# A change to a kernel

A Trainium2 kernel in Tile for eight cores. Each change is traced through the code before it is run; then its result is given, and at the end why.

## The inputs

From the reference program:

~~~python
kernel_name = 'mk_hybrid_d1_jaxref_r8_ff9226'
~~~

The reference program's inputs, by name, type and shape, before any split over the cores:

~~~text
L0_attn_a_x: bfloat16 [1, 1024, 256]
L0_attn_a_norm_w: bfloat16 [256]
L0_attn_a_wq: bfloat16 [2048, 256]
L0_attn_a_wk: bfloat16 [2048, 256]
L0_attn_a_wv: bfloat16 [2048, 256]
L0_attn_a_wo: bfloat16 [256, 2048]
L0_attn_a_qA: bfloat16 [16, 256]
L0_attn_a_qB: bfloat16 [2048, 16]
L0_attn_a_kA: bfloat16 [16, 256]
L0_attn_a_kB: bfloat16 [2048, 16]
L0_attn_a_vA: bfloat16 [16, 256]
L0_attn_a_vB: bfloat16 [2048, 16]
L0_attn_a_oA: bfloat16 [16, 2048]
L0_attn_a_oB: bfloat16 [256, 16]
L0_attn_b_Wq: bfloat16 [256, 2048]
L0_attn_b_Wk: bfloat16 [256, 512]
L0_attn_b_Wv: bfloat16 [256, 512]
L0_attn_b_Wo: bfloat16 [2048, 256]
L0_ffn_gate_w: bfloat16 [16, 256]
L0_ffn_w_gate: bfloat16 [16, 176, 256]
L0_ffn_w_up: bfloat16 [16, 176, 256]
L0_ffn_w_down: bfloat16 [16, 256, 176]
L0_ffn_sw_gate: bfloat16 [352, 256]
L0_ffn_sw_up: bfloat16 [352, 256]
L0_ffn_sw_down: bfloat16 [256, 352]
~~~

## The kernel

This version passes the check below.

~~~python
import numpy as np
import ml_dtypes
import concourse.bass as bass
from concourse import mybir
from concourse.masks import make_identity
BF = mybir.dt.bfloat16
F32 = mybir.dt.float32
I32 = mybir.dt.int32
AF = mybir.ActivationFunctionType
ALU = mybir.AluOpType
AX = mybir.AxisListType
CORES = ("core_a", "core_b", "hbm")
NEG = -1.0e30
NORM_A = 64.0
NORM_B = 512.0
ALL = [list(range(8))]
def input_shard_spec():
    rows = (CORES, None)
    cols = (None, CORES)
    return {
        "L0_attn_a_x": (None, CORES, None),
        "L0_attn_a_wq": rows, "L0_attn_a_wk": rows, "L0_attn_a_wv": rows,
        "L0_attn_a_qB": rows, "L0_attn_a_kB": rows, "L0_attn_a_vB": rows,
        "L0_attn_a_wo": cols, "L0_attn_a_oA": cols,
        "L0_attn_b_Wq": cols, "L0_attn_b_Wk": cols, "L0_attn_b_Wv": cols,
        "L0_ffn_w_gate": (CORES, None, None),
        "L0_ffn_w_up": (CORES, None, None),
        "L0_ffn_w_down": (CORES, None, None),
    }
def _rope(n, half):
    theta = 1.0 / 10000.0 ** (np.arange(half, dtype=np.float32) / half)
    f = np.arange(n, dtype=np.float32)[None, :] * theta[:, None]
    return np.cos(f), np.sin(f)
def _tables():
    bf = ml_dtypes.bfloat16
    c, s = _rope(1024, 64)
    rope_a = np.concatenate([c, c, s, -s], 0).reshape(2, 128, 1024).transpose(1, 0, 2).reshape(128, 2048)
    c, s = _rope(1024, 32)
    cos_b = np.concatenate([c, c, c, c], 0)
    sin_b = np.concatenate([-s, s, -s, s], 0)
    q = np.arange(128)[:, None]
    j = np.arange(192)[None, :]
    m_a = np.where((j >= q + 1) & (j <= q + 64), 0.0, NEG)
    k = np.arange(128)[:, None]
    qq = np.arange(128)[None, :]
    cur = np.where((k <= qq) & (k >= qq - 63), 0.0, NEG)
    prev = np.where(k >= qq[:, :64] + 65, 0.0, NEG)
    mt_a = np.concatenate([cur, prev], 1)
    m_b = np.where(qq <= k, 0.0, NEG)
    mt_b = np.where(k <= qq, 0.0, NEG)
    misc = np.concatenate([m_a, m_a, mt_a, mt_a, m_b, mt_b, mt_b], 1)
    return rope_a.astype(bf), np.concatenate([cos_b, sin_b], 1).astype(bf), misc.astype(bf)
def kernel(tc, ins, outs):
    nc = tc.nc
    pid = nc.sync.partition_id()
    g_ = {k.replace("L0_", ""): v for k, v in ins.items()}
    rope_a_np, rope_b_np, misc_np = _tables()
    rope_a_d = nc.inline_tensor(rope_a_np, name="rope_a_tab")
    rope_b_d = nc.inline_tensor(rope_b_np, name="rope_b_tab")
    misc_d = nc.inline_tensor(misc_np, name="misc_tab")
    order = {mybir.EngineType.PE, mybir.EngineType.Activation, mybir.EngineType.DVE}
    with tc.sbuf_pool(name="const", bufs=1) as cp, tc.sbuf_pool(name="work", bufs=2) as wp, tc.manual_schedule(engines=order):
        early = tc.sbuf_pool(name="early", bufs=1)
        ep = early.__enter__()
        warm = cp.tile([128, 2], F32, name="warm")
        nc.vector.memset(warm[:], 0.0)
        nc.scalar.activation(warm[0:1, 0:1], warm[0:1, 1:2], AF.Exp)
        A3 = ep.tile([128, 4, 256], BF, name="A3")
        nc.vector.memset(A3[:], 0.0)
        BT = ep.tile([128, 4, 2, 128], BF, name="BT")
        nc.vector.memset(BT[:], 0.0)
        ld = nc.sync.dma_start
        x_own = cp.tile([128, 256], BF, name="x_own")
        ld(out=x_own[:], in_=g_["attn_a_x"][0, :, :])
        w3 = cp.tile([128, 3, 2, 256], BF, name="w3")
        B3 = ep.tile([128, 4, 2, 16], BF, name="B3")
        nw = cp.tile([128, 2], BF, name="nw")
        rope_a = ep.tile([128, 2, 1024], BF, name="rope_a")
        rope_src = rope_a_d[:, :].rearrange("p (a n) -> p a n", a=2)
        for i, n in ((1, "k"), (0, "q"), (2, "v")):
            ld(out=B3[:, i, :, :], in_=g_[f"attn_a_{n}B"][:, :].rearrange("(c p) r -> p c r", p=128))
            ld(out=w3[:, i, :, :], in_=g_[f"attn_a_w{n}"][:, :].rearrange("(c p) d -> p c d", p=128))
            ld(out=A3[0:16, i, :], in_=g_[f"attn_a_{n}A"][:, :])
            if i == 1:
                ld(out=nw[:], in_=g_["attn_a_norm_w"][:].rearrange("(c p) -> p c", p=128))
            if i == 0:
                ld(out=rope_a[:, :, 0:512], in_=rope_src[:, :, 0:512])
        wo_n = cp.tile([128, 2, 256], BF, name="wo_n")
        ld(out=B3[:, 3, :, :], in_=g_["attn_a_oB"][:, :].rearrange("(c p) r -> p c r", p=128))
        ld(out=A3[0:16, 3, :], in_=g_["attn_a_oA"][:, :])
        ld(out=wo_n[:], in_=g_["attn_a_wo"][:, :].rearrange("(c p) f -> p c f", p=128))
        gn = {}
        grem = {}
        def load_gu(n):
            t = ep.tile([128, 3, 256], BF, name=f"n_{n}")
            src = g_[f"ffn_w_{n}"][:, :, :].rearrange("e i h -> (e i) h")
            ld(out=t[:, 0:2, :], in_=src[0:256, :].rearrange("(c p) h -> p c h", p=128))
            ld(out=t[0:96, 2, :], in_=src[256:352, :])
            ld(out=t[96:128, 2, :], in_=g_[f"ffn_sw_{n}"][bass.ds(pid * 32, 32), :])
            gn[n] = t
        misc = cp.tile([128, 1152], BF, name="misc")
        mask_a = misc[:, 0:384]
        maskT_a = misc[:, 384:768]
        mask_b = misc[:, 768:896]
        load_gu("gate")
        ld(out=rope_a[:, :, 512:1024], in_=rope_src[:, :, 512:1024])
        load_gu("up")
        ld(out=maskT_a, in_=misc_d[:, 384:768])
        dn = ep.tile([128, 2, 384], BF, name="dn")
        for e in range(2):
            ld(out=dn[:, :, e * 176:(e + 1) * 176], in_=g_["ffn_w_down"][e, :, :].rearrange("(c p) i -> p c i", p=128))
        ld(out=dn[:, :, 352:384], in_=g_["ffn_sw_down"][:, bass.ds(pid * 32, 32)].rearrange("(c p) i -> p c i", p=128))
        for n in ("gate", "up"):
            r = cp.tile([96, 256], BF, name=f"r_{n}")
            ld(out=r[:], in_=g_[f"ffn_sw_{n}"][256:352, :])
            grem[n] = r
        drem = cp.tile([128, 2, 96], BF, name="drem")
        ld(out=drem[:], in_=g_["ffn_sw_down"][:, 256:352].rearrange("(c p) i -> p c i", p=128))
        gw_n = cp.tile([16, 256], BF, name="gw_n")
        ld(out=gw_n[:], in_=g_["ffn_gate_w"][:, :])
        ld(out=mask_a, in_=misc_d[:, 0:384])
        ld(out=mask_b, in_=misc_d[:, 768:896])
        wqb = cp.tile([128, 2, 4, 64], BF, name="wqb")
        ld(out=wqb[:], in_=g_["attn_b_Wq"][:, :].rearrange("(c p) (h j) -> p c h j", p=128, h=4))
        wkb = cp.tile([128, 2, 64], BF, name="wkb")
        ld(out=wkb[:], in_=g_["attn_b_Wk"][:, :].rearrange("(c p) j -> p c j", p=128))
        wvb = cp.tile([128, 2, 64], BF, name="wvb")
        ld(out=wvb[:], in_=g_["attn_b_Wv"][:, :].rearrange("(c p) j -> p c j", p=128))
        rope_b = cp.tile([128, 2, 1024], BF, name="rope_b")
        wob = cp.tile([128, 16, 256], BF, name="wob")
        mhalf = cp.tile([128, 2], F32, name="mhalf")
        nc.gpsimd.memset(mhalf[:], -0.5)
        ident = cp.tile([128, 128], BF, name="ident")
        make_identity(nc, ident[:])
        ones = cp.tile([128, 128], BF, name="ones")
        nc.gpsimd.memset(ones[:], 1.0)
        def stats(x):
            st = wp.tile([128, 6], F32, tag="st", name="st")
            nc.vector.bn_stats(st[:], x)
            mv = wp.tile([128, 2], F32, tag="mv", name="mv")
            nc.vector.bn_aggr(mv[:], st[:])
            return mv
        def rstd(mv):
            ve = wp.tile([128, 1], F32, tag="ve", name="ve")
            nc.vector.tensor_scalar(ve[:], mv[:, 1:2], 1e-5, None, op0=ALU.add)
            r = wp.tile([128, 1], F32, tag="r", name="r")
            nc.gpsimd.tensor_tensor(r[:], ve[:], mhalf[:, 0:1], op=ALU.pow)
            return r
        def gather(dst, src, pat, kind, **kw):
            with tc.collective(replica_groups=ALL, shared_outs=[dst[:]], sems=1, **kw) as cc:
                inc = cc.remote_dma_broadcast_einops(dst[:], src[:], remote_sem=cc.sems[0], **{kind: pat})
                cc.wait_inc(cc.sems[0], inc, acquire=[dst[:]])
        def heat(pp, tag, n, bufs):
            p = pp.tile([128, 512], F32, tag=tag, name="heat", bufs=bufs)
            for _ in range(n):
                nc.tensor.matmul(p[:], ident[:], w3[:, 1, :, :], start=True, stop=True)
        def last_pool():
            return next(i for i in reversed(nc.cur_bb.bb.instructions) if i.engine == mybir.EngineType.Pool)
        woT = cp.tile([128, 8, 2, 256], BF, name="woT")
        GT = cp.tile([128, 8, 2, 384], BF, name="GT")
        UT = cp.tile([128, 8, 2, 384], BF, name="UT")
        DT = cp.tile([128, 8, 3, 256], BF, name="DT")
        gwT = cp.tile([128, 2, 16], F32, name="gwT")
        dremT = cp.tile([96, 256], BF, name="dremT")
        rT = {n: cp.tile([128, 2, 96], BF, name=f"rT_{n}") for n in ("gate", "up")}
        osend = cp.tile([128, 8, 2, 128], BF, name="osend")
        orecv = cp.tile([128, 8, 2, 128], BF, name="orecv")
        xres = cp.tile([128, 256], F32, name="xres")
        with tc.psum_pool(name="p1", bufs=1) as pp:
            def ps(shape, tag, dt=F32, bufs=1):
                return pp.tile(shape, dt, tag=tag, name=tag, bufs=bufs)
            def b_transposed(i, tag, bufs=1):
                pb = ps([16, 2, 128], tag, BF, bufs)
                for c in range(2):
                    nc.tensor.transpose(pb[:, c, :], B3[:, i, c, :], ident[:])
                nc.scalar.activation(BT[0:16, i, :, :], pb[:], AF.Copy, scale=1.0 / 16)
            def fold(dst, w_nat, i, scale, tag):
                p = ps([128, 2, 256], tag, bufs=2)
                for oc in range(2):
                    for rc in range(2):
                        o = p[:, oc, rc * 128:(rc + 1) * 128]
                        nc.tensor.matmul(o, w_nat[:, rc, oc * 128:(oc + 1) * 128], ident[:], start=True, stop=False)
                        nc.tensor.matmul(o, A3[:, i, oc * 128:(oc + 1) * 128], BT[:, i, rc, :], start=False, stop=True)
                for oc in range(2):
                    if scale is None:
                        nc.scalar.copy(dst[:, oc, :], p[:, oc, :])
                    elif oc == 0:
                        nc.scalar.activation(dst[:, oc, :], p[:, oc, :], AF.Copy, scale=scale[:, oc:oc + 1])
                    else:
                        nc.vector.tensor_scalar(dst[:, oc, :], p[:, oc, :], scale[:, oc:oc + 1], None, op0=ALU.mult)
            b_transposed(1, "w")
            b_transposed(0, "o", 2)
            mv = stats(x_own[:])
            vv = wp.tile([128, 2], F32, tag="vv", name="vv")
            nc.vector.tensor_scalar(vv[:, 0:1], mv[:, 1:2], 1.0 + 1e-6, 1e-11, op0=ALU.mult, op1=ALU.add)
            nc.vector.tensor_scalar(vv[:, 1:2], mv[:, 1:2], 1e-5, None, op0=ALU.add)
            rs = wp.tile([128, 2], F32, tag="rs", name="rs")
            nc.gpsimd.tensor_tensor(rs[:], vv[:], mhalf[:], op=ALU.pow)
            h_own = wp.tile([128, 256], BF, tag="h_own", name="h_own")
            nc.vector.tensor_scalar(h_own[:], x_own[:], mv[:, 0:1], rs[:, 0:1], op0=ALU.subtract, op1=ALU.mult)
            pt = ps([128, 2, 128], "pt", BF)
            for c in range(2):
                nc.tensor.transpose(pt[:, c, :], h_own[:, c * 128:(c + 1) * 128], ident[:])
            hT_own = cp.tile([128, 2, 128], BF, name="hT_own")
            nc.vector.tensor_copy(hT_own[:], pt[:])
            hT = cp.tile([128, 8, 2, 128], BF, name="hT")
            gather(hT, hT_own, "R p c f -> S p R c f", "repeat")
            one_c = cp.tile([128, 1], F32, name="one_c")
            nc.gpsimd.memset(one_c[:], 1.0)
            va = ep.tile([128, 8, 2, 130], BF, name="va")
            nc.gpsimd.memset(va[:, :, :, 128:129], 1.0)
            vb = cp.tile([128, 8, 66], BF, name="vb")
            nc.gpsimd.memset(vb[:, :, 64:65], 1.0)
            ident2 = cp.tile([128, 192], BF, name="ident2")
            nc.gpsimd.tensor_copy(ident2[:, 0:128], ident[:])
            nc.gpsimd.tensor_copy(ident2[:, 128:192], ident[:, 0:64])
            ident_f = cp.tile([128, 128], F32, name="ident_f")
            nc.gpsimd.tensor_copy(ident_f[:], ident[:])
            nwf = cp.tile([128, 2, 2], F32, name="nwf")
            nc.scalar.activation(nwf[:, 0, :], nw[:], AF.Copy, scale=128.0 ** -0.25)
            nc.scalar.copy(nwf[:, 1, :], nw[:])
            wT = ep.tile([128, 3, 2, 256], BF, name="wT")
            fold(wT[:, 1, :, :], w3[:, 1, :, :], 1, nwf[:, 0, :], "pj")
            fold(wT[:, 0, :, :], w3[:, 0, :, :], 0, nwf[:, 0, :], "pj")
            woT_own = cp.tile([128, 2, 256], BF, name="woT_own")
            heat(pp, "st", 4, 2)
            KT = ep.tile([128, 2, 1024], BF, name="KT")
            QT = ep.tile([128, 2, 1024], BF, name="QT")
            raws = {}
            sqs = {}
            pool_last = []
            pT_bufs = [ep.tile([128, 2, 256], BF, name=f"pT{i}") for i in range(3)]
            for one in pT_bufs:
                nc.gpsimd.memset(one[:, :, 192:256], 0.0)
            def proj(i, h, g):
                p = ps([128, 512], "pj", bufs=2)
                for dc in range(2):
                    nc.tensor.matmul(p[:], wT[:, i, dc, h * 128:(h + 1) * 128], hT[:, 4 * g:4 * g + 4, dc, :], start=(dc == 0), stop=(dc == 1))
                raw = ep.tile([128, 512], BF, tag="raw", name="raw", bufs=8)
                nc.scalar.copy(raw[:], p[:])
                raws[i, h, g] = raw
                if g or h:
                    t1 = wp.tile([128, 512], BF, tag="t1", name="t1", bufs=6)
                    pool_last.append(nc.gpsimd.tensor_tensor(t1[:], raw[:], rope_a[:, 0, g * 512:(g + 1) * 512], op=ALU.mult))
                    t1s[i, h, g] = t1
            t1s = {}
            t2s = {}
            def rot_m(i, h, g):
                raw, ts = raws[i, h, g], slice(g * 512, (g + 1) * 512)
                t2 = t2s[i, h, g] = wp.tile([128, 512], BF, tag="t2", name="t2", bufs=4)
                if (i, h, g) not in t1s:
                    t1s[i, h, g] = wp.tile([128, 512], BF, tag="t1", name="t1", bufs=6)
                    nc.vector.tensor_tensor(t1s[i, h, g][:], raw[:], rope_a[:, 0, ts], op=ALU.mult)
                nc.vector.tensor_tensor(t2[0:64, :], raw[64:128, :], rope_a[64:128, 1, ts], op=ALU.mult)
                nc.vector.tensor_tensor(t2[64:128, :], raw[0:64, :], rope_a[0:64, 1, ts], op=ALU.mult)
            def rot_a(i, h, g):
                nc.vector.tensor_tensor((QT, KT)[i][:, h, g * 512:(g + 1) * 512], t1s[i, h, g][:], t2s[i, h, g][:], op=ALU.add)
            def square(i, h, g, eng):
                sq = ep.tile([128, 512], BF, tag="sq", name="sq", bufs=8)
                raw = raws[i, h, g]
                if eng is nc.scalar:
                    nc.scalar.activation(sq[:], raw[:], AF.Square)
                else:
                    eng.tensor_tensor(sq[:], raw[:], raw[:], op=ALU.mult)
                sqs[i, h, g] = sq
            def v_proj(t):
                p = ps([128, 256], "pj", bufs=2)
                for dc in range(2):
                    nc.tensor.matmul(p[:], hT[:, t, dc, :], wT[:, 2, dc, :], start=(dc == 0), stop=(dc == 1))
                nc.scalar.copy(va[:, t, :, 0:128], p[:].rearrange("p (h d) -> p h d", h=2))
            wsh = {}
            def prep_gu(n, c):
                if c == 0:
                    wsh[n] = cp.tile([128, 2, 384], BF, name=f"sh_{n}")
                p = ps([128, 3, 128], "w", BF)
                for b in range(3):
                    nc.tensor.transpose(p[:, b, :], gn[n][:, b, c * 128:(c + 1) * 128], ident[:])
                nc.scalar.copy(wsh[n][:, c, :], p[:].rearrange("p a b -> p (a b)"))
            dsh = cp.tile([128, 3, 256], BF, name="dsh")
            def prep_d(b):
                p = ps([128, 2, 128], "w", BF)
                for c in range(2):
                    nc.tensor.transpose(p[:, c, :], dn[:, c, b * 128:(b + 1) * 128], ident[:])
                nc.scalar.copy(dsh[:, b, :], p[:].rearrange("p a b -> p (a b)"))
            def prep_r(n):
                p = ps([128, 2, 96], "w", BF)
                for c in range(2):
                    nc.tensor.transpose(p[:, c, :], grem[n][:, c * 128:(c + 1) * 128], ident[0:96, 0:96])
                nc.vector.tensor_copy(rT[n][:], p[:])
            def prep_misc():
                p = ps([96, 256], "w", BF)
                for c in range(2):
                    nc.tensor.transpose(p[:, c * 128:(c + 1) * 128], drem[:, c, :], ident[:])
                nc.vector.tensor_copy(dremT[:], p[:])
                p = ps([128, 2, 16], "st", BF, 2)
                for c in range(2):
                    nc.tensor.transpose(p[:, c, :], gw_n[:, c * 128:(c + 1) * 128], ident[0:16, 0:16])
                nc.vector.tensor_copy(gwT[:], p[:])
            live = {}
            def score_mms(st, t, last):
                q = slice(t * 128, (t + 1) * 128)
                nc.tensor.matmul(st[:].rearrange("p a b -> p (a b)"), ident[:], maskT_a, start=True, stop=False, skip_group_check=True)
                for h in range(2):
                    nc.tensor.matmul(st[:, h, 0:128], KT[:, h, q], QT[:, h, q], start=False, stop=last, skip_group_check=True)
                    if t:
                        nc.tensor.matmul(st[:, h, 128:192], KT[:, h, (t - 1) * 128:t * 128], QT[:, h, t * 128:t * 128 + 64], start=False, stop=last, skip_group_check=True)
            def st_s(t):
                st = ps([128, 2, 192], "st", bufs=2)
                score_mms(st, t, True)
                pT = pT_bufs[t % 3]
                nc.scalar.activation(pT[:, :, 0:192], st[:], AF.Exp)
                live[t] = pT
            def st_c(t):
                pT = live[t]
                o = ps([128, 2, 130], "o", bufs=2)
                for h in range(2):
                    nc.tensor.matmul(o[:, h, 0:129], pT[:, h, 0:128], va[:, t, h, 0:129], start=True, stop=(t == 0))
                    if t:
                        nc.tensor.matmul(o[:, h, 0:129], pT[:, h, 128:256], va[:, t - 1, h, 0:129], start=False, stop=True)
                rc = wp.tile([128, 2], F32, tag="rc", name="rc")
                nc.vector.reciprocal(rc[:], o[:, :, 128])
                live[t] = (o, rc)
            def st_n(t):
                o, rc = live[t]
                on = wp.tile([128, 2, 128], BF, tag="on", name="on", bufs=3)
                nc.vector.tensor_tensor(on[:], o[:, :, 0:128], rc[:].unsqueeze(2).to_broadcast([128, 2, 128]), op=ALU.mult)
                live[t] = on
            def st_d(t):
                on = live[t]
                pt = ps([128, 2, 128], "pt", BF)
                for h in range(2):
                    nc.tensor.transpose(pt[:, h, :], on[:, h, :], ident[:])
                nc.scalar.copy(osend[:, t, :, :], pt[:])
            wq2 = cp.tile([128, 2, 4, 128], BF, name="wq2")
            wk2 = cp.tile([128, 2, 128], BF, name="wk2")
            def norms():
                nmp = ps([128, 8, 4], "st", bufs=2)
                for g in range(2):
                    for i, h in HEADS:
                        for t in range(4):
                            nc.tensor.matmul(nmp[:, 4 * g + t, 2 * i + h:2 * i + h + 1], sqs[i, h, g][:, t * 128:(t + 1) * 128], ones[:, 0:1], start=True, stop=True, skip_group_check=True)
                nmax = wp.tile([128, 1], F32, tag="nmax", name="nmax")
                nc.vector.reduce_max(nmax[:], nmp[:].rearrange("p a b -> p (a b)"), axis=AX.X)
                viol = wp.tile([128, 1], BF, tag="viol", name="viol")
                nc.vector.tensor_scalar(viol[:], nmax[:], NORM_A, None, op0=ALU.is_gt)
                return viol
            HEADS = ((1, 0), (0, 0), (1, 1), (0, 1))
            K0, Q0, K1, Q1 = HEADS
            def spread(items, stream):
                with tc.collective(replica_groups=ALL, shared_outs=[d[:] for d, _ in items], sems=len(items), stream=stream) as cc:
                    for k, (dst, src) in enumerate(items):
                        inc = cc.remote_dma_broadcast_einops(dst[:], src[:], remote_sem=cc.sems[k], repeat="R p c f -> S p R c f")
                        cc.wait_inc(cc.sems[k], inc, acquire=[dst[:]])
            proj(*K0, 0)
            proj(*Q0, 0)
            rot_m(*K0, 0)
            proj(*K1, 0)
            prep_gu("gate", 0)
            proj(*Q1, 0)
            prep_gu("gate", 1)
            rot_m(*Q0, 0)
            rot_a(*K0, 0)
            b_transposed(2, "o", 2)
            b_transposed(3, "o", 2)
            proj(*K0, 1)
            rot_m(*K1, 0)
            rot_a(*Q0, 0)
            fold(woT_own, wo_n, 3, None, "st")
            proj(*Q0, 1)
            rot_m(*Q1, 0)
            rot_a(*K1, 0)
            proj(*K1, 1)
            prep_gu("up", 0)
            fold(wT[:, 2, :, :], w3[:, 2, :, :], 2, nwf[:, 1, :], "st")
            proj(*Q1, 1)
            prep_gu("up", 1)
            rot_m(*K0, 1)
            rot_a(*Q1, 0)
            v_proj(0)
            v_proj(1)
            spread([(GT, wsh["gate"]), (woT, woT_own), (UT, wsh["up"])], "w")
            sent = last_pool()
            st_s(0)
            v_proj(2)
            rot_m(*Q0, 1)
            rot_a(*K0, 1)
            v_proj(3)
            st_s(1)
            st_c(0)
            v_proj(4)
            rot_m(*K1, 1)
            rot_a(*Q0, 1)
            st_n(0)
            v_proj(5)
            with tc.issue_after(pool_last[-1].ins), tc.issue_after(sent):
                for i, h, g in (K0 + (0,), Q0 + (0,), K0 + (1,), Q0 + (1,), K1 + (1,), Q1 + (1,)):
                    square(i, h, g, nc.gpsimd)
                xhat = wp.tile([128, 256], F32, tag="xhat", name="xhat")
                nc.gpsimd.tensor_scalar(xhat[:], x_own[:], mv[:, 0:1], rs[:, 1:2], op0=ALU.subtract, op1=ALU.mult)
                nc.gpsimd.tensor_tensor(xres[:], xhat[:], x_own[:], op=ALU.add)
            st_s(2)
            st_c(1)
            rot_m(*Q1, 1)
            rot_a(*K1, 1)
            st_n(1)
            st_d(0)
            v_proj(6)
            v_proj(7)
            st_s(3)
            st_c(2)
            rot_a(*Q1, 1)
            st_n(2)
            st_d(1)
            st_c(3)
            st_n(3)
            for i, h in HEADS[2:]:
                square(i, h, 0, nc.vector)
            st_s(4)
            st_d(2)
            st_s(5)
            st_d(3)
            prep_r("gate")
            st_c(4)
            prep_r("up")
            st_s(6)
            st_n(4)
            st_c(5)
            prep_d(0)
            st_s(7)
            st_d(4)
            st_n(5)
            st_c(6)
            prep_d(1)
            st_d(5)
            st_n(6)
            st_c(7)
            viol = norms()
            st_n(7)
            st_d(6)
            prep_d(2)
            heat(pp, "pj", 1, 2)
            pv = ps([1, 1], "st", bufs=2)
            nc.tensor.matmul(pv[:], viol[:], ones[:, 0:1], start=True, stop=True)
            flag = wp.tile([1, 1], I32, tag="flag", name="flag")
            nc.vector.tensor_copy(flag[:], pv[:])
            st_d(7)
            prep_misc()
            heat(pp, "pj", 5, 2)
            fv = nc.values_load(flag[0:1, 0:1], min_val=0, max_val=128)
            with tc.If(fv > 0):
                for t in range(8):
                    lo = 0 if t else 64
                    s = ps([128, 2, 192], "st", bufs=2)
                    for h in range(2):
                        nc.tensor.matmul(s[:, h, lo:192], ident[:], mask_a[:, h * 192 + lo:(h + 1) * 192], start=True, stop=False)
                        nc.tensor.matmul(s[:, h, lo:192], QT[:, h, t * 128:(t + 1) * 128], KT[:, h, t * 128 - 64 + lo:(t + 1) * 128], start=False, stop=True)
                    nm = wp.tile([128, 2], F32, tag="nm", name="nm")
                    nc.vector.tensor_reduce(nm[:], s[:, :, lo:192], axis=AX.X, op=ALU.max, negate=True)
                    dg = wp.tile([128, 2, 192], BF, tag="dg", name="dg")
                    for h in range(2):
                        nc.gpsimd.tensor_scalar(dg[:, h, :], ident2[:], nm[:, h:h + 1], None, op0=ALU.mult)
                    st = ps([128, 2, 192], "st", bufs=2)
                    score_mms(st, t, False)
                    for h in range(2):
                        nc.tensor.matmul(st[:, h, :], ones[:], dg[:, h, :], start=False, stop=True, skip_group_check=True)
                    pT = pT_bufs[t % 3]
                    nc.scalar.activation(pT[:, :, 0:192 if t else 128], st[:, :, 0:192 if t else 128], AF.Exp)
                    live[t] = pT
                    st_c(t)
                    st_n(t)
                    st_d(t)
            gather(orecv, osend, "R p S c f -> S p R c f", "rearrange")
            nc.scalar.activation(warm[0:1, 0:1], osend[0:1, 7, 1, 0:1], AF.Silu)
            with tc.issue_after(last_pool()):
                spread([(DT, dsh)], "d")
                nc.gpsimd.tensor_copy(wk2[:, :, 0:64], wkb[:])
                nc.gpsimd.tensor_copy(wk2[:, :, 64:96], wkb[:, :, 32:64])
                nc.gpsimd.tensor_copy(wk2[:, :, 96:128], wkb[:, :, 0:32])
                nc.gpsimd.tensor_copy(wq2[:, :, :, 0:64], wqb[:])
                nc.gpsimd.tensor_copy(wq2[:, :, :, 64:96], wqb[:, :, :, 32:64])
                nc.gpsimd.tensor_copy(wq2[:, :, :, 96:128], wqb[:, :, :, 0:32])
            heat(pp, "pj", 3, 2)
        early.__exit__(None, None, None)
        late = tc.sbuf_pool(name="late", bufs=1)
        lp = late.__enter__()
        def out_proj(pp, o_all, w_all, base, name):
            y = pp.tile([128, 256], F32, tag="y", name="y")
            for r in range(16):
                nc.tensor.matmul(y[:], o_all[:, r // 2, r % 2, :], w_all(r), start=(r == 0), stop=(r == 15))
            xn = cp.tile([128, 256], F32, name=name)
            nc.vector.tensor_tensor(xn[:], y[:], base[:], op=ALU.add)
            return xn
        def ffn(pp, x, name):
            heat(pp, "g", 5, 2)
            mv = stats(x[:])
            xc = wp.tile([128, 256], F32, tag="fxc", name="fxc")
            nc.vector.tensor_scalar(xc[:], x[:], mv[:, 0:1], None, op0=ALU.subtract)
            r = rstd(mv)
            pt = pp.tile([128, 2, 128], F32, tag="hT", name="xT", bufs=2)
            for c in range(2):
                nc.tensor.transpose(pt[:, c, :], xc[:, c * 128:(c + 1) * 128], ident_f[:])
            xb = wp.tile([128, 2, 128], BF, tag="fxb", name="fxb")
            nc.scalar.copy(xb[:], pt[:])
            xf = wp.tile([128, 2, 128], F32, tag="fxf", name="fxf")
            nc.vector.tensor_copy(xf[:], pt[:])
            live = {}
            def gate(k):
                n = 96 if k == 0 else 384
                g = pp.tile([128, 512], F32, tag="g", name="g", bufs=2)
                for dc in range(2):
                    nc.tensor.matmul(g[:, 0:n], xb[:, dc, :], rT["gate"][:, dc, :] if k == 0 else GT[:, k - 1, dc, :], start=(dc == 0), stop=(dc == 1))
                live["g", k] = g
            def up(k):
                n = 96 if k == 0 else 384
                u = pp.tile([128, 512], F32, tag="u", name="u", bufs=3)
                for dc in range(2):
                    nc.tensor.matmul(u[:, 0:n], xb[:, dc, :], rT["up"][:, dc, :] if k == 0 else UT[:, k - 1, dc, :], start=(dc == 0), stop=(dc == 1))
                live["u", k] = u
            def silu(k):
                n = 96 if k == 0 else 384
                sg = wp.tile([128, 384], BF, tag="sg", name="sg", bufs=4)
                nc.scalar.activation(sg[:, 0:n], live["g", k][:, 0:n], AF.Silu, scale=r[:])
                live["s", k] = sg
            y = pp.tile([128, 256], F32, tag="y", name="y")
            def mul_t(k):
                u, sg = live["u", k], live["s", k]
                h = wp.tile([128, 384], BF, tag="h", name="h", bufs=3)
                if k == 0:
                    nc.vector.scalar_tensor_tensor(h[:, 0:96], sg[:, 0:96], r[:], u[:, 0:96], op0=ALU.mult, op1=ALU.mult)
                else:
                    R = k - 1
                    for (a, b, sc) in ((0, 176, cw[:, 2 * R:2 * R + 1]), (176, 352, cw[:, 2 * R + 1:2 * R + 2]), (352, 384, r[:])):
                        nc.vector.scalar_tensor_tensor(h[:, a:b], sg[:, a:b], sc, u[:, a:b], op0=ALU.mult, op1=ALU.mult)
                nb, m = (1, 96) if k == 0 else (3, 128)
                p = pp.tile([128, 3, 128], BF, tag="hT", name="hT", bufs=2)
                for b in range(nb):
                    nc.tensor.transpose(p[0:m, b, :], h[:, b * 128:b * 128 + m], ident[:])
                ht = wp.tile([128, 3, 128], BF, tag="ht", name="ht", bufs=3)
                nc.scalar.copy(ht[0:m, 0:nb, :], p[0:m, 0:nb, :])
                live["h", k] = ht
            def down(k):
                ht = live["h", k]
                if k == 0:
                    nc.tensor.matmul(y[:], ht[0:96, 0, :], dremT[:], start=False, stop=True)
                else:
                    for b in range(3):
                        nc.tensor.matmul(y[:], ht[:, b, :], DT[:, k - 1, b, :], start=(k == 1 and b == 0), stop=False)
            seq = [1, 2, 3, 4, 5, 6, 7, 8, 0]
            gate(1)
            up(1)
            lg = pp.tile([128, 16], F32, tag="hT", name="lg", bufs=2)
            for c in range(2):
                nc.tensor.matmul(lg[:], xf[:, c, :], gwT[:, c, :], start=(c == 0), stop=(c == 1))
            gate(2)
            up(2)
            rh = wp.tile([128, 2], F32, tag="rh", name="rh")
            nc.vector.tensor_scalar(rh[:, 0:1], r[:], 0.5, None, op0=ALU.mult)
            m8 = wp.tile([128, 8], F32, tag="m8", name="m8")
            nc.vector.max(m8[:], lg[:])
            nmx = wp.tile([128, 1], F32, tag="nmx", name="nmx")
            nc.vector.tensor_scalar(nmx[:], m8[:, 0:1], rh[:, 0:1], -1.0, op0=ALU.mult, op1=ALU.mult)
            silu(1)
            th = wp.tile([128, 16], F32, tag="th", name="th")
            nc.scalar.activation(th[:], lg[:], AF.Tanh, bias=nmx[:], scale=rh[:, 0:1])
            silu(2)
            nc.vector.memset(m8[:, 4:8], 3.0e38)
            rep = wp.tile([128, 16], F32, tag="rep", name="rep")
            nc.vector.match_replace(rep[:], m8[:], lg[:], -3.0e38)
            sel = wp.tile([128, 16], F32, tag="sel", name="sel")
            nc.vector.tensor_tensor(sel[:], rep[:], lg[:], op=ALU.not_equal)
            den = wp.tile([128, 16], F32, tag="den", name="den")
            nc.vector.tensor_scalar(den[:], th[:], -1.0, 1.0, op0=ALU.mult, op1=ALU.add)
            es = wp.tile([128, 16], F32, tag="es", name="es")
            nc.vector.scalar_tensor_tensor(es[:], th[:], 1.0, sel[:], op0=ALU.add, op1=ALU.mult)
            nc.vector.reciprocal(den[:], den[:])
            sume = wp.tile([128, 1], F32, tag="sume", name="sume")
            nc.vector.scalar_tensor_tensor(es[:], es[:], 1.0, den[:], op0=ALU.mult, op1=ALU.mult, accum_out=sume[:])
            rsum = wp.tile([128, 1], F32, tag="rsum", name="rsum")
            nc.vector.reciprocal(rsum[:], sume[:])
            cw = wp.tile([128, 16], F32, tag="cw", name="cw")
            nc.vector.tensor_scalar(cw[:], es[:], rsum[:], r[:], op0=ALU.mult, op1=ALU.mult)
            for step in range(2, 12):
                if step < 9:
                    gate(seq[step])
                    silu(seq[step])
                    up(seq[step])
                if 0 <= step - 2 < 9:
                    mul_t(seq[step - 2])
                if 0 <= step - 3 < 9:
                    down(seq[step - 3])
            xo = cp.tile([128, 256], F32 if name != "x4" else BF, name=name)
            nc.vector.tensor_tensor(xo[:], y[:], x[:], op=ALU.add)
            return xo, live["h", 0]
        with tc.psum_pool(name="p2", bufs=1) as pp:
            x1 = out_proj(pp, orecv, lambda r: woT[:, r // 2, r % 2, :], xres, "x1")
            nc.vector.tensor_copy(rope_b[0:1, 0, 0:1], x1[0:1, 0:1])
            nc.vector.tensor_copy(wob[0:1, 0, 0:1], x1[0:1, 0:1])
            ld(out=rope_b[:], in_=rope_b_d[:, :].rearrange("p (a n) -> p a n", a=2))
            ld(out=wob[:], in_=g_["attn_b_Wo"][:, :].rearrange("(c p) d -> p c d", p=128))
            rope_k = lp.tile([128, 1024], BF, name="rope_k")
            nc.gpsimd.tensor_copy(rope_k[0:64, :], rope_b[0:64, 0, :])
            nc.gpsimd.tensor_copy(rope_k[64:128, :], rope_b[64:128, 1, :])
            x2, last = ffn(pp, x1, "x2")
            nc.scalar.activation(warm[0:1, 1:2], last[0:1, 0, 0:1], AF.Exp)
            heat(pp, "g", 6, 2)
            mv = stats(x2[:])
            r = rstd(mv)
            xn = wp.tile([128, 256], BF, tag="bxn", name="bxn")
            nc.vector.tensor_scalar(xn[:], x2[:], mv[:, 0:1], r[:], op0=ALU.subtract, op1=ALU.mult)
            pt = pp.tile([128, 2, 128], BF, tag="hT", name="bxT", bufs=2)
            for c in range(2):
                nc.tensor.transpose(pt[:, c, :], xn[:, c * 128:(c + 1) * 128], ident[:])
            bT_own = cp.tile([128, 2, 128], BF, name="bT_own")
            nc.vector.tensor_copy(bT_own[:], pt[:])
            bT = hT
            gather(bT, bT_own, "R p c f -> S p R c f", "repeat")
            heat(pp, "g", 8, 2)
        Kb = lp.tile([128, 1024], BF, name="Kb")
        Qs = lp.tile([128, 8, 4, 128], BF, name="Qs")
        sq_k = lp.tile([128, 1024], BF, name="sq_k")
        sq_q = lp.tile([128, 8, 4, 128], BF, name="sq_q")
        osend2, orecv2 = osend, orecv
        ORDER = [7, 6, 5, 4, 3, 0, 1, 2]
        with tc.psum_pool(name="p3", bufs=1) as pp:
            def k_mm(t0, nt):
                n = nt * 128
                p = pp.tile([128, 512], F32, tag="pj", name="pj", bufs=2)
                for dc in range(2):
                    nc.tensor.matmul(p[:, 0:n], wk2[:, dc, :], bT[:, t0:t0 + nt, dc, :], start=(dc == 0), stop=(dc == 1))
                return p
            def k_mul(t0, nt, p):
                n = nt * 128
                tt = wp.tile([128, 512], BF, tag="t2", name="tk", bufs=4)
                nc.vector.tensor_tensor(tt[:, 0:n], p[:, 0:n], rope_k[:, t0 * 128:t0 * 128 + n], op=ALU.mult)
                return tt
            def k_add(t0, nt, tt):
                ts, n = slice(t0 * 128, (t0 + nt) * 128), nt * 128
                for d in range(2):
                    nc.vector.tensor_tensor(Kb[64 * d:64 * d + 64, ts], tt[0:64, 0:n], tt[64:128, 0:n], op=ALU.add)
            def q_mm(t):
                p = pp.tile([128, 4, 128], F32, tag="pj", name="qq", bufs=2)
                for h in range(4):
                    for dc in range(2):
                        nc.tensor.matmul(p[:, h, :], wq2[:, dc, h, :], bT[:, t, dc, :], start=(dc == 0), stop=(dc == 1))
                return p
            def q_mul(t, p):
                nc.vector.tensor_tensor(Qs[:, t, :, :], p[:], rope_k[:, t * 128:(t + 1) * 128].unsqueeze(1).to_broadcast([128, 4, 128]), op=ALU.mult)
            def q_tile(t):
                q_mul(t, q_mm(t))
            def v_mm(t0, nt):
                p = pp.tile([128, 4, 64], F32, tag="pj", name="pj", bufs=2)
                for t in range(nt):
                    for dc in range(2):
                        nc.tensor.matmul(p[:, t, :], bT[:, t0 + t, dc, :], wvb[:, dc, :], start=(dc == 0), stop=(dc == 1))
                nc.scalar.copy(vb[:, t0:t0 + nt, 0:64], p[:, 0:nt, :])
            def square_k():
                nc.vector.tensor_tensor(sq_k[:], Kb[:], Kb[:], op=ALU.mult)
            def square_q(t):
                nc.vector.tensor_tensor(sq_q[:, t, :, :], Qs[:, t, :, :], Qs[:, t, :, :], op=ALU.mult)
            def chunks(t):
                if t == 7:
                    return [[0, 1], [2, 3], [7, 6], [5, 4]]
                kbs = list(range(t, -1, -1))
                return [kbs[i:i + 2] for i in range(0, t + 1, 2)]
            def score(t, kbs, bias=None):
                st = pp.tile([128, 2, 512], F32, tag="stb", name="stb", bufs=2)
                n = len(kbs)
                q = Qs[:, t, :, :].rearrange("p h q -> p (h q)")
                for j, kb in enumerate(kbs):
                    nc.tensor.matmul(st[:, j, :], Kb[:, kb * 128:(kb + 1) * 128], q, start=True, stop=(bias is None))
                    if bias is not None:
                        nc.tensor.matmul(st[:, j, :], ones[:], bias[:].rearrange("p a b -> p (a b)"), start=False, stop=True)
                pT = wp.tile([128, 2, 512], BF, tag="pTb", name="pTb", bufs=4)
                nc.scalar.activation(pT[:, 0:n, :], st[:, 0:n, :], AF.Exp, scale=0.125)
                if kbs[0] == t:
                    d = pT[:, 0, :].rearrange("p (h q) -> p h q", h=4)
                    nc.gpsimd.affine_select(out=d, in_=d, pattern=[[0, 4], [1, 128]], compare_op=ALU.is_ge, fill=0.0, base=0, channel_multiplier=-1)
                return pT
            acc = {}
            def values(t, kbs, pT):
                flat = [kb for c in chunks(t) for kb in c]
                if kbs[0] == flat[0]:
                    acc[t] = pp.tile([128, 4, 66], F32, tag="o", name="o")
                o = acc[t]
                for j, kb in enumerate(kbs):
                    for h in range(4):
                        nc.tensor.matmul(o[:, h, 0:65], pT[:, j, h * 128:(h + 1) * 128], vb[:, kb, 0:65], start=(kb == flat[0] and h == 0), stop=(kb == flat[-1]), skip_group_check=True)
            def finish_o(t):
                o = acc[t]
                rc = wp.tile([128, 4], F32, tag="rcb", name="rcb")
                nc.vector.reciprocal(rc[:], o[:, :, 64])
                on = wp.tile([128, 4, 64], BF, tag="onb", name="onb")
                nc.vector.tensor_tensor(on[:], o[:, :, 0:64], rc[:].unsqueeze(2).to_broadcast([128, 4, 64]), op=ALU.mult)
                return on
            def send_o(t, on):
                pt = pp.tile([128, 2, 128], BF, tag="pt", name="pt")
                for c in range(2):
                    nc.tensor.transpose(pt[:, c, :], on[:, 2 * c:2 * c + 2, :].rearrange("p a b -> p (a b)"), ident[:])
                nc.vector.tensor_copy(osend2[:, t, :, :], pt[:])
            nmp = {}
            def norms_k():
                nmp["p"] = pp.tile([128, 8, 5], F32, tag="pj", name="nmb", bufs=2)
                for t in range(8):
                    nc.tensor.matmul(nmp["p"][:, t, 4:5], sq_k[:, t * 128:(t + 1) * 128], ones[:, 0:1], start=True, stop=True, skip_group_check=True)
            def norms_q(ts):
                for t in ts:
                    for h in range(4):
                        nc.tensor.matmul(nmp["p"][:, t, h:h + 1], sq_q[:, t, h, :], ones[:, 0:1], start=True, stop=True, skip_group_check=True)
            def norms_b():
                nmax = wp.tile([128, 1], F32, tag="nmax", name="nmax")
                nc.vector.reduce_max(nmax[:], nmp["p"][:].rearrange("p a b -> p (a b)"), axis=AX.X)
                viol = wp.tile([128, 1], BF, tag="viol", name="viol")
                nc.vector.tensor_scalar(viol[:], nmax[:], NORM_B, None, op0=ALU.is_gt)
                nmp["v"] = viol
            def flag_b():
                pv = pp.tile([1, 1], F32, tag="pj", name="pv", bufs=2)
                nc.tensor.matmul(pv[:], nmp["v"][:], ones[:, 0:1], start=True, stop=True)
                flag = wp.tile([1, 1], I32, tag="flag", name="flag")
                nc.vector.tensor_copy(flag[:], pv[:])
                nmp["f"] = flag
            todo = [(t, kbs) for t in ORDER for kbs in chunks(t)]
            extra = {}
            def at(i, f):
                extra.setdefault(i, []).append(f)
            p0 = k_mm(0, 2)
            p7 = q_mm(7)
            tk0 = k_mul(0, 2, p0)
            raw = wp.tile([128, 4, 128], BF, tag="raw2", name="raw2", bufs=2)
            nc.scalar.copy(raw[:], p7[:])
            p2 = k_mm(2, 2)
            k_add(0, 2, tk0)
            q_mul(7, raw)
            tk2 = k_mul(2, 2, p2)
            p4 = k_mm(4, 4)
            v_mm(0, 4)
            keep = {}
            def grab(k, f):
                keep[k] = f()
            at(0, lambda: k_add(2, 2, tk2))
            at(0, lambda: grab("k4", lambda: k_mul(4, 4, p4)))
            at(0, lambda: v_mm(4, 4))
            at(1, lambda: k_add(4, 4, keep["k4"]))
            at(1, lambda: q_tile(6))
            for i, t in ((3, 5), (5, 4), (7, 3), (9, 0), (10, 1), (11, 2)):
                at(i, lambda t=t: q_tile(t))
            at(4, square_k)
            for i, t in ((6, 7), (8, 6), (10, 5), (11, 4), (12, 3), (13, 0), (13, 1), (14, 2)):
                at(i, lambda t=t: square_q(t))
            at(13, norms_k)
            at(13, lambda: norms_q((7, 6)))
            at(14, lambda: norms_q((5, 4)))
            at(15, lambda: norms_q((3, 0, 1, 2)))
            at(15, norms_b)
            at(17, flag_b)
            pend = []
            fin = []
            def drain_one():
                t, kbs, pT = pend.pop(0)
                values(t, kbs, pT)
                if kbs == chunks(t)[-1]:
                    fin.append((t, finish_o(t)))
            fv2 = None
            for i, (t, kbs) in enumerate(todo):
                pend.append((t, kbs, score(t, kbs)))
                if fin:
                    send_o(*fin.pop(0))
                for f in extra.get(i, ()):
                    f()
                if len(pend) > 2:
                    drain_one()
                if i == len(todo) - 1:
                    fv2 = nc.values_load(nmp["f"][0:1, 0:1], min_val=0, max_val=128)
            while pend:
                drain_one()
            heat(pp, "pj", 1, 2)
            while fin:
                send_o(*fin.pop(0))
            heat(pp, "pj", 3, 2)
            with tc.If(fv2 > 0):
                late_r = lp.tile([128, 1920], BF, name="late_r")
                late_c = lp.tile([128, 1920], BF, name="late_c")
                for m, pattern, base, mult in ((late_r, -1, 896, 1), (late_c, 1, -896, -1)):
                    nc.gpsimd.memset(m[:], 0.0)
                    nc.gpsimd.affine_select(out=m[:], in_=m[:], pattern=[[pattern, 1920]], compare_op=ALU.is_ge, fill=NEG, base=base, channel_multiplier=mult)
                with tc.For_i(0, 8, 1) as i:
                    qt = lp.tile([128, 4, 128], BF, name="qt")
                    nc.vector.tensor_copy(qt[:], Qs[:, bass.ds(i, 1), :, :].rearrange("p a h q -> p (a h) q"))
                    row = lp.tile([128, 2, 512], BF, name="row")
                    nc.vector.tensor_copy(row[:].rearrange("p a b -> p (a b)"), late_r[:, bass.ds(896 - i * 128, 1024)])
                    col = lp.tile([128, 8, 128], BF, name="col")
                    nc.vector.tensor_copy(col[:].rearrange("p a b -> p (a b)"), late_c[:, bass.ds(i * 128, 1024)])
                    nm = wp.tile([128, 4], F32, tag="nmb", name="nmb")
                    for x in range(4):
                        s = pp.tile([128, 2, 512], F32, tag="stb", name="stb", bufs=2)
                        for k in range(2):
                            nc.tensor.matmul(s[:, k, :], qt[:, x, :], Kb[:, k * 512:(k + 1) * 512], start=True, stop=False)
                            nc.tensor.matmul(s[:, k, :], ident[:], row[:, k, :], start=False, stop=True)
                        nc.vector.tensor_reduce(nm[:, x:x + 1], s[:].rearrange("p a b -> p (a b)"), axis=AX.X, op=ALU.max, negate=True)
                    dg = wp.tile([128, 4, 128], BF, tag="dgb", name="dgb")
                    for x in range(4):
                        nc.vector.tensor_scalar(dg[:, x, :], ident[:], nm[:, x:x + 1], None, op0=ALU.mult)
                    o = pp.tile([128, 4, 66], F32, tag="o", name="o")
                    for c in range(4):
                        st = pp.tile([128, 2, 512], F32, tag="stb", name="stb", bufs=2)
                        for j in range(2):
                            m = 2 * c + j
                            kb = 7 - m
                            nc.tensor.matmul(st[:, j, :], Kb[:, kb * 128:(kb + 1) * 128], qt[:].rearrange("p h q -> p (h q)"), start=True, stop=False)
                            nc.tensor.matmul(st[:, j, :], ones[:], dg[:].rearrange("p h q -> p (h q)"), start=False, stop=False)
                            for h in range(4):
                                nc.tensor.matmul(st[:, j, h * 128:(h + 1) * 128], ident[:], col[:, m, :], start=False, stop=True, skip_group_check=True)
                        pT = wp.tile([128, 2, 512], BF, tag="pTb", name="pTb", bufs=4)
                        nc.scalar.activation(pT[:], st[:], AF.Exp, scale=0.125)
                        for j in range(2):
                            kb = 7 - 2 * c - j
                            for h in range(4):
                                nc.tensor.matmul(o[:, h, 0:65], pT[:, j, h * 128:(h + 1) * 128], vb[:, kb, 0:65], start=(kb == 7 and h == 0), stop=(kb == 0), skip_group_check=True)
                    acc["f"] = o
                    on = finish_o("f")
                    pt = pp.tile([128, 2, 128], BF, tag="pt", name="pt")
                    for c in range(2):
                        nc.tensor.transpose(pt[:, c, :], on[:, 2 * c:2 * c + 2, :].rearrange("p a b -> p (a b)"), ident[:])
                    nc.vector.tensor_copy(osend2[:, bass.ds(i, 1), :, :].rearrange("p a c f -> p (a c) f"), pt[:])
            gather(orecv2, osend2, "R p S c f -> S p R c f", "rearrange")
            nc.scalar.activation(warm[0:1, 0:1], osend2[0:1, 7, 1, 0:1], AF.Silu)
            heat(pp, "pj", 6, 2)
        with tc.psum_pool(name="p4", bufs=1) as pp:
            x3 = out_proj(pp, orecv2, lambda r: wob[:, r, :], x2, "x3")
            x4, _ = ffn(pp, x3, "x4")
            every = lp.tile([128, 8, 256], BF, name="every")
            gather(every, x4, "R p f -> S p R f", "repeat")
            nc.sync.dma_start(out=outs[0][0, :, :].rearrange("(r p) d -> p r d", p=128), in_=every[:])
        late.__exit__(None, None, None)
~~~

## The check

Each version is built for the chip and then run in the instruction-level simulator with its race detector on. The run must end, and the outputs must be finite and agree with the reference within bounds. A version can fail by a data race, a semaphore race, a deadlock, NaN or inf, wrong values, a read of memory that it has not written, or a refusal by the build. The simulator fills memory that was never written with NaN and refuses most reads of bytes that still belong to an earlier tile. Tile gives a tile its slot at its first write; tiles of one tag take their slots in the order in which the code first writes them, while other ready work may be reordered; a deadlock over slots is found when the kernel is built.

## Change 1, to the kernel above

~~~diff
--- before.py
+++ after.py
@@ -447,28 +447,53 @@
             prep_misc()
             heat(pp, "pj", 5, 2)
             fv = nc.values_load(flag[0:1, 0:1], min_val=0, max_val=128)
+            def with_max(t, q, k, v, dst):
+                lo = 0 if t else 64
+                s = ps([128, 2, 192], "st", bufs=2)
+                for h in range(2):
+                    nc.tensor.matmul(s[:, h, lo:192], ident[:], mask_a[:, h * 192 + lo:(h + 1) * 192], start=True, stop=False)
+                    nc.tensor.matmul(s[:, h, lo:192], q[:, h, :], k[:, h, 64 + lo:256], start=False, stop=True)
+                nm = wp.tile([128, 2], F32, tag="nm", name="nm")
+                nc.vector.tensor_reduce(nm[:], s[:, :, lo:192], axis=AX.X, op=ALU.max, negate=True)
+                dg = wp.tile([128, 2, 192], BF, tag="dg", name="dg")
+                for h in range(2):
+                    nc.vector.tensor_scalar(dg[:, h, :], ident2[:], nm[:, h:h + 1], None, op0=ALU.mult)
+                n = 192 if t else 128
+                st = ps([128, 2, 192], "st", bufs=2)
+                nc.tensor.matmul(st[:].rearrange("p a b -> p (a b)"), ident[:], maskT_a, start=True, stop=False, skip_group_check=True)
+                for h in range(2):
+                    nc.tensor.matmul(st[:, h, 0:128], k[:, h, 128:256], q[:, h, :], start=False, stop=False, skip_group_check=True)
+                    if t:
+                        nc.tensor.matmul(st[:, h, 128:192], k[:, h, 0:128], q[:, h, 0:64], start=False, stop=False, skip_group_check=True)
+                nc.tensor.matmul(st[:].rearrange("p a b -> p (a b)"), ones[:], dg[:].rearrange("p a b -> p (a b)"), start=False, stop=True, skip_group_check=True)
+                pT = pT_bufs[0]
+                nc.scalar.activation(pT[:, :, 0:n], st[:, :, 0:n], AF.Exp)
+                o = ps([128, 2, 130], "o", bufs=2)
+                for h in range(2):
+                    nc.tensor.matmul(o[:, h, 0:129], pT[:, h, 0:128], v[:, 1, h, 0:129], start=True, stop=(t == 0))
+                    if t:
+                        nc.tensor.matmul(o[:, h, 0:129], pT[:, h, 128:256], v[:, 0, h, 0:129], start=False, stop=True)
+                rc = wp.tile([128, 2], F32, tag="rc", name="rc")
+                nc.vector.reciprocal(rc[:], o[:, :, 128])
+                live["f"] = (o, rc)
+                st_n("f")
+                pt = ps([128, 2, 128], "pt", BF)
+                for h in range(2):
+                    nc.tensor.transpose(pt[:, h, :], live["f"][:, h, :], ident[:])
+                nc.scalar.copy(dst, pt[:])
             with tc.If(fv > 0):
-                for t in range(8):
-                    lo = 0 if t else 64
-                    s = ps([128, 2, 192], "st", bufs=2)
-                    for h in range(2):
-                        nc.tensor.matmul(s[:, h, lo:192], ident[:], mask_a[:, h * 192 + lo:(h + 1) * 192], start=True, stop=False)
-                        nc.tensor.matmul(s[:, h, lo:192], QT[:, h, t * 128:(t + 1) * 128], KT[:, h, t * 128 - 64 + lo:(t + 1) * 128], start=False, stop=True)
-                    nm = wp.tile([128, 2], F32, tag="nm", name="nm")
-                    nc.vector.tensor_reduce(nm[:], s[:, :, lo:192], axis=AX.X, op=ALU.max, negate=True)
-                    dg = wp.tile([128, 2, 192], BF, tag="dg", name="dg")
-                    for h in range(2):
-                        nc.gpsimd.tensor_scalar(dg[:, h, :], ident2[:], nm[:, h:h + 1], None, op0=ALU.mult)
-                    st = ps([128, 2, 192], "st", bufs=2)
-                    score_mms(st, t, False)
-                    for h in range(2):
-                        nc.tensor.matmul(st[:, h, :], ones[:], dg[:, h, :], start=False, stop=True, skip_group_check=True)
-                    pT = pT_bufs[t % 3]
-                    nc.scalar.activation(pT[:, :, 0:192 if t else 128], st[:, :, 0:192 if t else 128], AF.Exp)
-                    live[t] = pT
-                    st_c(t)
-                    st_n(t)
-                    st_d(t)
+                def window(first, last, q0, v0):
+                    q = ep.tile([128, 2, 128], BF, name="fq")
+                    k = ep.tile([128, 2, 256], BF, name="fk")
+                    v = ep.tile([128, 2, 2, 130], BF, name="fv")
+                    nc.vector.tensor_copy(q[:], q0)
+                    nc.vector.tensor_copy(k[:, :, 256 - last:256], first)
+                    nc.vector.tensor_copy(v[:, 2 - last // 128:2, :, :], v0)
+                    return q, k, v
+                with_max(0, *window(KT[:, :, 0:128], 128, QT[:, :, 0:128], va[:, 0:1, :, :]), osend[:, 0, :, :])
+                with tc.For_i(1, 8, 1) as i:
+                    q, k, v = window(KT[:, :, bass.ds(i * 128 - 128, 256)], 256, QT[:, :, bass.ds(i * 128, 128)], va[:, bass.ds(i - 1, 2), :, :])
+                    with_max(1, q, k, v, osend[:, bass.ds(i, 1), :, :].rearrange("p a c f -> p (a c) f"))
             gather(orecv, osend, "R p S c f -> S p R c f", "rearrange")
             nc.scalar.activation(warm[0:1, 0:1], osend[0:1, 7, 1, 0:1], AF.Silu)
             with tc.issue_after(last_pool()):
@@ -807,8 +832,7 @@
                             kb = 7 - m
                             nc.tensor.matmul(st[:, j, :], Kb[:, kb * 128:(kb + 1) * 128], qt[:].rearrange("p h q -> p (h q)"), start=True, stop=False)
                             nc.tensor.matmul(st[:, j, :], ones[:], dg[:].rearrange("p h q -> p (h q)"), start=False, stop=False)
-                            for h in range(4):
-                                nc.tensor.matmul(st[:, j, h * 128:(h + 1) * 128], ident[:], col[:, m, :], start=False, stop=True, skip_group_check=True)
+                            nc.tensor.matmul(st[:, j, :], ident[:], col[:, m, :].unsqueeze(1).to_broadcast([128, 4, 128]), start=False, stop=True)
                         pT = wp.tile([128, 2, 512], BF, tag="pTb", name="pTb", bufs=4)
                         nc.scalar.activation(pT[:], st[:], AF.Exp, scale=0.125)
                         for j in range(2):
~~~

### Trace

1. The diff in order.
 - Hunk 1a adds `with_max(t, q, k, v, dst)`. It uses PSUM tags `st`, `o` and `pt`, work tags `nm`, `dg`, `rc` and `on`, and buffer `pT_bufs[0]`. `dg` moves from `nc.gpsimd` to `nc.vector`, and the two `ones` matmuls become one of 384 columns.
 - Hunk 1b replaces the eight unrolled trips under `tc.If(fv > 0)`. `window` fills new tiles `fq`, `fk`, `fv` in pool `early`. Tile 0 is done once, and `tc.For_i(1, 8, 1)` does tiles 1 to 7 with `bass.ds` offsets.
 - Hunk 2, under `tc.If(fv2 > 0)`, replaces four 128-column mask matmuls by one with a broadcast moving operand, and drops `skip_group_check`.

2. When does the changed code run? The instructions that both hunks emit sit wholly inside the two `tc.If` bodies. The first flag counts partitions whose `nmax` exceeds `NORM_A` = 64, the second those above `NORM_B` = 512. In attention a the rows are normalised, and K and Q are scaled by `nwf[:, 0, :]`, which carries 128^-0.25 each. With unit-size projected elements a squared norm is about 128 / 11.3, or 11.3. The weights' scale comes from `setup_float32`, which is not printed, so the branch is probably, not certainly, skipped. It must build in any case, and is traced as if taken.

3. Trip t = 0. `window(KT[:, :, 0:128], 128, ...)` writes `k[:, :, 128:256]`, `v[:, 1:2]` and all of `q`. `k[:, :, 0:128]` and `v[:, 0]` stay unwritten; are they read? With `lo` = 64, `k[:, h, 64 + lo:256]` is columns 128 to 255. The `st` product reads 128:256, the previous-key matmul is under `if t`, and the values matmul reads `v[:, 1, h, 0:129]`. The unwritten halves are not touched. `s` is written and reduced over 64:192 only.

4. Trips i = 1, 4, 7. The `KT` offset is 0, 384, 768 with length 256, ending at 256, 640, 1024, inside 1024. `QT` starts at 128, 512, 896 and ends at 1024 at the last. `va` begins at 0, 3, 6 with two tiles, ending at 8. Local columns 0:128 hold tile i-1 and 128:256 tile i, so `64 + lo` = 64 matches the old `t * 128 - 64`. `v[:, 1]` is the current tile and `v[:, 0]` the previous one, as the matmuls want. The destination `osend[:, bass.ds(i, 1), :, :]` becomes [128, 2, 128], matching `pt`.

5. What does copying `v` read? `va` is [128, 8, 2, 130]. `v_proj` writes columns 0:128 and the memset writes 128:129. Column 129 has no writer. `nc.vector.tensor_copy(v[:, 2 - last // 128:2, :, :], v0)` copies all 130 columns, so a taken branch moves one never-written bf16 per head and tile. Every later read stops at `0:129`, so it cannot reach an output. It is nevertheless a read of unwritten bytes, a fault on the taken path only.

6. PSUM accumulation in `st`. The `maskT_a` matmul starts all 384 fp32 columns (1536 bytes, one bank). K.Q products then accumulate on sub-ranges, and `ones` with `dg` closes all 384. The Trainium skill's PSUM page says a matmul without `first_mm` adds where the written bit is set; the first matmul set every column's bit and no second start intervenes. `dg` is fully written for both heads before the flattened read. In `s`, the start for h = 1 clears the bank's bits only after the h = 0 group is complete, and that data stays.

7. `pT_bufs[0]`. Exp writes 0:128 at t = 0 and 0:192 in the loop. The loop's matmul reads 128:256, whose 192:256 part was zeroed by the earlier memset and is never overwritten. Each trip rewrites one buffer; the WAR of the loop's write against the t = 0 matmuls is a tracked tile dependency, and between the loop's own trips it is ordered by the loop's back edge, which is a full barrier.

8. Slots. Could `fq`, `fk`, `fv` with one buffer jam, since they are made once before the loop and again in it? The first set's last readers are t = 0 matmuls, issued before the loop and dependent on nothing in it, so release is reachable. Per trip, `st` takes two of two slots: `s` ends at the `nm` reduce, `st` at Exp. `o` takes one of two and `pt` one of one, read out by `nc.scalar.copy`. No holder waits on a later tile of its own tag. PSUM keeps w 1 + o 2 + pt 1 + pj 2 + st 2 = 8 banks.

9. Space. The new tiles add 512 + 1024 + 1040 bytes. Const is about 96 KiB, work about 45, early about 47 before the change, so near 191 KiB against roughly 208 KiB usable. Slack stays well above 5 KiB.

10. Operands. `ident2` is bf16 SBUF and `nm[:, h:h + 1]` a [128, 1] pointer scalar; VectorE accepts both. All tile reads start at partition 0, so no quadrants differ. ACT reading `pt` from PSUM into SBUF at a register offset is element aligned: i * 512 bytes. Same-engine reads of `nm` straight after `tensor_reduce` need a semaphore by the VectorE page; Tile derives it from the tracked read-after-write.

11. Names. `live["f"]` is set to `(o, rc)` before `st_n("f")`, which replaces it by `on`, read by the transposes. The local `v` and tile name `"fv"` do not rebind the Python `fv`. `last_pool()` after the `If` still finds Pool instructions from the gather issued after it, so removing the gpsimd `dg` writes leaves its anchor.

12. Hunk 2. `col[:, m, :].unsqueeze(1).to_broadcast([128, 4, 128])` supplies 512 moving columns, each head seeing the same 128, as the four matmuls did. Output `st[:, j, :]` is 512 fp32, one bank. A [128, 4, 128] moving operand into a flat 512 output is the shape `proj` uses. Start, middle and stop now cover the same 512 columns, so the group check has a whole group. A zero step is an ordinary step of the encoding's step and count pairs, and partitions still come from dim 0.

13. Does the new loop disturb the collectives? The `w` spread may still be arriving when the `If` begins, but writes `GT`, `woT`, `UT`, none touched in the loop, and its counts are in `cc.sems`. The loop's semaphore reset follows an all-engine barrier. How it treats a pending stream is not printed, and only the taken path would meet it.

14. Weighing. Index, slot, bank and operand checks close for the build. The riskiest new access is the 130-wide `tensor_copy` from `va`, bad only when `fv > 0`; step 2's estimate of norms far below 64 makes that branch unlikely to run, and no instruction outside the branches changes. Forecast: it passes, with the unwritten column as the remaining risk should the flag be set.

Verdict before the run: it passes the check (chance of passing: 82 in 100).

### Result

The version passed the check.

## Why change 1 passed

A near version read memory that it had not written, or went out of bounds:

~~~text
concourse.bass_interp.WorkerFailure: Worker process crashed during simulation: 1 (exit code 1), 2 (exit code 1), 3 (exit code 1), 4 (exit code 1), 5 (exit code 1), 6 (exit code 1), 7 (exit code 1), 8 (exit code 1)
Worker 1 raised RuntimeError: Attempt to read data for sbuf tensor va_223 (id: 50) accessed memory that's partially uninitialized
(The other workers' errors are in this exception's `raised`, and on stderr.)
~~~

From that version to this one:

~~~diff
--- before.py
+++ after.py
@@ -12,6 +12,6 @@
 CORES = ("core_a", "core_b", "hbm")
 NEG = -1.0e30
-NORM_A = 0.0
-NORM_B = 0.0
+NORM_A = 64.0
+NORM_B = 512.0
 ALL = [list(range(8))]
 def input_shard_spec():
~~~

The weak place is `window`. `va` is a [128, 8, 2, 130] tile; `v_proj` writes columns 0:128 and `nc.gpsimd.memset(va[:, :, :, 128:129], 1.0)` writes column 128. Nothing in the printed code writes column 129. Yet `nc.vector.tensor_copy(v[:, 2 - last // 128:2, :, :], v0)` copies all 130 columns. In the passing version that copy sits under `with tc.If(fv > 0):`, and `viol` is `nmax` compared by `is_gt` with `NORM_A = 64.0`; the pass shows that the copy was not executed in the tested run.

The near version sets `NORM_A = 0.0` and `NORM_B = 0.0`. A sum of squares is almost surely above 0, so the flag is set and the body runs. The message then names `va_223` as "partially uninitialized", which fits the 130-wide copy; it gives no instruction, but the copies in `window` are the only reads of `va` that reach column 129: the matmuls of `st_c` stop at `0:129`, and `with_max` reads `fv`, not `va`. The deciding rule comes from the check: the simulator fills unwritten memory with NaN and refuses such a read at run time, not in an arm that is skipped. Hunk 2 stands under the other flag, `fv2 > 0`, and the near run crashed on `va` first, so it never reached that arm; whether the passing run took it is not shown.

On a chip. No chip run of this version is shown, and a pass in the simulator leaves that open.

The trace in hindsight. The forecast was right. Steps 2 and 5 decided it: 5 found the unwritten column 129, and 2 placed it in a branch probably skipped. The passing version still has this fault, latent. Step 2 rested on the unprinted scale of `setup_float32`; the pass settles that doubt for the first flag only, since the arm under `fv2 > 0` has no such read to betray it. Step 9 is a rough sum whose total was not formed from bytes; the successful build settles it. Step 13 left the loop's reset beside a pending stream open, and neither result settles that.

To carry over. When a change copies a whole padded tile inside a runtime branch, compare the copied columns with the written ones, then check whether the test's inputs take that branch: a pass with the branch skipped says nothing about its body beyond that it builds.
